# A change to a kernel

A Trainium2 kernel in Tile for eight cores. Each change is traced through the code before it is run; then its result is given, and at the end why.

## The inputs

From the reference program:

~~~python
kernel_name = 'mk_xattn_ffn_d1_seqx_r8_694b48'
~~~

The reference program's inputs, by name, type and shape, before any split over the cores:

~~~text
x: bfloat16 [8, 256, 128]
ctx_2048: bfloat16 [8, 512, 256]
L0_xattn_w_qkv: bfloat16 [384, 128]
L0_xattn_w_proj: bfloat16 [128, 128]
L0_xattn_b_proj: bfloat16 [128]
L0_ffn_conf_w: bfloat16 [8, 128]
L0_ffn_conf_b: bfloat16 [8]
L0_ffn_gate_w: bfloat16 [8, 512, 128]
L0_ffn_up_w: bfloat16 [8, 512, 128]
L0_ffn_down_w: bfloat16 [8, 128, 512]
L0_ffn_wealth: bfloat16 [8]
~~~

## The kernel

This version passes the check below.

~~~python
from concourse import mybir
from concourse.masks import make_identity
F32 = mybir.dt.float32
BF = mybir.dt.bfloat16
ACT = mybir.ActivationFunctionType
ALU = mybir.AluOpType
AX = mybir.AxisListType
GROUPS = [list(range(8))]
def input_shard_spec():
    d = ("core_a", "core_b", "hbm")
    return {
        "x": (d, None, None),
        "ctx_2048": (d, None, None),
        "L0_ffn_gate_w": (d, None, None),
        "L0_ffn_up_w": (d, None, None),
        "L0_ffn_down_w": (d, None, None),
    }
def kernel(tc, ins, outs):
    nc = tc.nc
    out = outs[0]
    x, ctx = ins["x"], ins["ctx_2048"]
    with (
        tc.sbuf_pool(name="const", bufs=1) as cp,
        tc.sbuf_pool(name="work", bufs=3) as wp,
        tc.sbuf_pool(name="pexp", bufs=4) as pp,
        tc.psum_pool(name="psS", bufs=2) as psS,
        tc.psum_pool(name="psA", bufs=2) as psA,
    ):
        x_sb = cp.tile([128, 2, 128], BF, name="x_sb")
        nc.sync.dma_start(out=x_sb[:], in_=x[0].rearrange("(t p) c -> p t c", p=128))
        wq_sb = cp.tile([128, 3, 128], BF, name="wq_sb")
        nc.scalar.dma_start(out=wq_sb[:], in_=ins["L0_xattn_w_qkv"][:, :].rearrange("(t p) c -> p t c", p=128))
        ctx_sb = cp.tile([128, 4, 256], BF, name="ctx_sb")
        nc.sync.dma_start(out=ctx_sb[:], in_=ctx[0].rearrange("(t p) c -> p t c", p=128))
        gw_sb = cp.tile([128, 4, 128], BF, name="gw_sb")
        uw_sb = cp.tile([128, 4, 128], BF, name="uw_sb")
        dw_sb = cp.tile([128, 512], BF, name="dw_sb")
        nc.sync.dma_start(out=gw_sb[:], in_=ins["L0_ffn_gate_w"][0].rearrange("(t p) c -> p t c", p=128))
        nc.scalar.dma_start(out=uw_sb[:], in_=ins["L0_ffn_up_w"][0].rearrange("(t p) c -> p t c", p=128))
        nc.sync.dma_start(out=dw_sb[:], in_=ins["L0_ffn_down_w"][0])
        wp_sb = cp.tile([128, 128], BF, name="wp_sb")
        nc.scalar.dma_start(out=wp_sb[:], in_=ins["L0_xattn_w_proj"][:, :])
        cw_sb = cp.tile([8, 128], BF, name="cw_sb")
        nc.sync.dma_start(out=cw_sb[:], in_=ins["L0_ffn_conf_w"][:, :])
        bp_sb = cp.tile([128, 128], BF, name="bp_sb")
        nc.sync.dma_start(out=bp_sb[:], in_=ins["L0_xattn_b_proj"][:].partition_broadcast(128))
        cb_sb = cp.tile([128, 8], BF, name="cb_sb")
        nc.sync.dma_start(out=cb_sb[:], in_=ins["L0_ffn_conf_b"][:].partition_broadcast(128))
        we_sb = cp.tile([128, 8], BF, name="we_sb")
        nc.sync.dma_start(out=we_sb[:], in_=ins["L0_ffn_wealth"][:].partition_broadcast(128))
        ident = cp.tile([128, 128], BF, name="ident")
        make_identity(nc, ident[:])
        neghalf = cp.tile([128, 2], F32, name="neghalf")
        nc.gpsimd.memset(neghalf[:], -0.5)
        maskf = cp.tile([128, 16, 128], BF, name="maskf")
        msk = cp.tile([128, 16], F32, name="msk")
        nc.vector.tensor_reduce(out=msk[:], in_=ident[:].rearrange("p (h d) -> p h d", d=8), axis=AX.X, op=ALU.add)
        nc.vector.tensor_copy(out=maskf[:], in_=msk[:].unsqueeze(2).to_broadcast([128, 16, 128]))
        vx = cp.tile([128, 6, 16, 9], BF, name="vx")
        nc.gpsimd.memset(vx[:], 1.0)
        iota8 = cp.tile([128, 8], F32, name="iota8")
        nc.gpsimd.iota(iota8[:], pattern=[[1, 8]], base=0, channel_multiplier=0, allow_small_or_imprecise_dtypes=True)
        nc.gpsimd.tensor_copy(out=vx[:, 0:4, :, 0:8], in_=ctx_sb[:, :, 128:256].rearrange("p t (h d) -> p t h d", d=8))
        def layernorm(src, dst, ntile, tag):
            st = wp.tile([128, ntile, 6], F32, name="st", tag="st" + tag)
            mv = wp.tile([128, ntile, 2], F32, name="mv", tag="mv" + tag)
            for t in range(ntile):
                nc.vector.bn_stats(out=st[:, t, :], in_=src[:, t, :])
            for t in range(ntile):
                nc.vector.bn_aggr(out=mv[:, t, :], in_=st[:, t, :])
            ve = wp.tile([128, ntile], F32, name="ve", tag="ve" + tag)
            nc.gpsimd.tensor_scalar(out=ve[:], in0=mv[:, :, 1], scalar1=1e-5, scalar2=None, op0=ALU.add)
            rs = wp.tile([128, ntile], F32, name="rs", tag="rs" + tag)
            nc.gpsimd.tensor_tensor(out=rs[:], in0=ve[:], in1=neghalf[:, 0:ntile], op=ALU.pow)
            for t in range(ntile):
                nc.vector.tensor_scalar(out=dst[:, t, :], in0=src[:, t, :], scalar1=mv[:, t, 0:1], scalar2=rs[:, t:t + 1], op0=ALU.subtract, op1=ALU.mult)
        xn = cp.tile([128, 2, 128], BF, name="xn")
        layernorm(x_sb, xn, 2, "a")
        wqT = cp.tile([128, 3, 128], BF, name="wqT")
        ps = psA.tile([128, 3, 128], BF, name="pst", tag="a")
        for t in range(3):
            nc.tensor.transpose(ps[:, t, :], wq_sb[:, t, :], ident[:])
        nc.scalar.copy(out=wqT[:], in_=ps[:])
        kT = cp.tile([128, 768], BF, name="kT")
        ps = psA.tile([128, 4, 128], BF, name="pst", tag="a")
        for t in range(4):
            nc.tensor.transpose(ps[:, t, :], ctx_sb[:, t, 0:128], ident[:])
        nc.scalar.copy(out=kT[:, 0:512], in_=ps[:].rearrange("p a b -> p (a b)"))
        xnT = cp.tile([128, 256], BF, name="xnT")
        ps = psA.tile([128, 2, 128], BF, name="pst", tag="a")
        for t in range(2):
            nc.tensor.transpose(ps[:, t, :], xn[:, t, :], ident[:])
        nc.vector.tensor_copy(out=xnT[:], in_=ps[:].rearrange("p a b -> p (a b)"))
        qk = psA.tile([128, 2, 256], F32, name="qk", tag="a")
        nc.tensor.matmul(qk[:, 0, :], wqT[:, 0, :], xnT[:], start=True, stop=True)
        nc.tensor.matmul(qk[:, 1, :], wqT[:, 1, :], xnT[:], start=True, stop=True)
        qT = cp.tile([128, 256], BF, name="qT")
        nc.vector.tensor_copy(out=qT[:], in_=qk[:, 0, :])
        nc.vector.tensor_copy(out=kT[:, 512:768], in_=qk[:, 1, :])
        vs = psA.tile([128, 2, 128], F32, name="vs", tag="a")
        for t in range(2):
            nc.tensor.matmul(vs[:, t, :], xnT[:, t * 128:(t + 1) * 128], wqT[:, 2, :], start=True, stop=True)
        nc.vector.tensor_copy(out=vx[:, 4:6, :, 0:8], in_=vs[:].rearrange("p t (h d) -> p t h d", d=8))
        qblk = cp.tile([128, 2, 16, 128], BF, name="qblk")
        for t in range(2):
            for hq in range(4):
                nc.vector.tensor_tensor(
                    out=qblk[:, t, hq * 4:hq * 4 + 4, :],
                    in0=qT[:, t * 128:(t + 1) * 128].unsqueeze(1).to_broadcast([128, 4, 128]),
                    in1=maskf[:, hq * 4:hq * 4 + 4, :], op=ALU.mult)
        wT = cp.tile([128, 12, 128], BF, name="wT")
        wall = cp.tile([128, 8, 12, 128], BF, name="wall")
        for j, srcw in enumerate((gw_sb, uw_sb, dw_sb)):
            ps = psA.tile([128, 4, 128], BF, name="pst", tag="a")
            for t in range(4):
                s = srcw[:, t, :] if j < 2 else srcw[:, t * 128:(t + 1) * 128]
                nc.tensor.transpose(ps[:, t, :], s, ident[:])
            nc.vector.tensor_copy(out=wT[:, j * 4:j * 4 + 4, :], in_=ps[:])
        with tc.collective(replica_groups=GROUPS, shared_outs=[wall[:]], sems=1) as cc:
            cc.remote_dma_broadcast_einops(
                wall[:].rearrange("p r a b -> p r (a b)"), wT[:].rearrange("p a b -> p (a b)"), remote_sem=cc.sems[0], repeat="R p f -> S p R f")
            cc.wait_inc(cc.sems[0], 16, acquire=[wall[:]])
        wpT = cp.tile([128, 128], BF, name="wpT")
        cwT = cp.tile([128, 8], BF, name="cwT")
        ps = psA.tile([128, 2, 128], BF, name="pst", tag="a")
        nc.tensor.transpose(ps[:, 0, :], wp_sb[:], ident[:])
        nc.tensor.transpose(ps[:, 1, 0:8], cw_sb[:], ident[0:8, 0:8])
        nc.vector.tensor_copy(out=wpT[:], in_=ps[:, 0, :])
        nc.vector.tensor_copy(out=cwT[:], in_=ps[:, 1, 0:8])
        xb = cp.tile([128, 2, 128], F32, name="xb")
        for t in range(2):
            nc.gpsimd.tensor_tensor(out=xb[:, t, :], in0=x_sb[:, t, :], in1=bp_sb[:], op=ALU.add)
        SC = 8 ** -0.5
        x1 = cp.tile([128, 2, 128], F32, name="x1")
        x2 = cp.tile([128, 2, 128], BF, name="x2")
        x2T = cp.tile([128, 256], BF, name="x2T")
        comb = cp.tile([128, 2, 8], F32, name="comb")
        def s_unit(t, j):
            sp = psS.tile([128, 3, 512], F32, name="sp", tag="s")
            for b in range(3):
                u = 3 * j + b
                kt, hq = u // 4, u % 4
                nc.tensor.matmul(sp[:, b, :], kT[:, kt * 128:(kt + 1) * 128],
                                 qblk[:, t, hq * 4:hq * 4 + 4, :].rearrange("p a b -> p (a b)"), start=True, stop=True)
            pe = pp.tile([128, 3, 4, 128], BF, name="pe", tag="pe")
            nc.scalar.activation(out=pe[:].rearrange("p a b c -> p a (b c)"), in_=sp[:], func=ACT.Exp, scale=SC)
            return pe
        def pv_unit(o, pe, j):
            for b in range(3):
                u = 3 * j + b
                kt, hq = u // 4, u % 4
                for hh in range(4):
                    h = hq * 4 + hh
                    nc.tensor.matmul(o[:, h, :], pe[:, b, hh, :], vx[:, kt, h, :],
                                     start=(u == 0 and hh == 0), stop=(kt == 5), skip_group_check=True)
        for t in range(2):
            o = psA.tile([128, 16, 9], F32, name="o", tag="a")
            prev = None
            for j in range(8):
                pe = s_unit(t, j)
                if prev is not None:
                    pv_unit(o, prev, j - 1)
                prev = pe
            pv_unit(o, prev, 7)
            rd = wp.tile([128, 16], F32, name="rd")
            nc.vector.reciprocal(out=rd[:], in_=o[:, :, 8])
            a = wp.tile([128, 16, 8], BF, name="a")
            nc.vector.tensor_tensor(out=a[:], in0=o[:, :, 0:8], in1=rd[:].unsqueeze(2).to_broadcast([128, 16, 8]), op=ALU.mult)
            ps = psA.tile([128, 128], BF, name="pst", tag="a")
            nc.tensor.transpose(ps[:], a[:].rearrange("p h d -> p (h d)"), ident[:])
            aT = wp.tile([128, 128], BF, name="aT")
            nc.vector.tensor_copy(out=aT[:], in_=ps[:])
            pj = psA.tile([128, 128], F32, name="pj", tag="a")
            nc.tensor.matmul(pj[:], aT[:], wpT[:], start=True, stop=True)
            nc.vector.tensor_tensor(out=x1[:, t, :], in0=pj[:], in1=xb[:, t, :], op=ALU.add)
            layernorm(x1[:, t:t + 1, :], x2[:, t:t + 1, :], 1, "b")
            ps = psA.tile([128, 128], BF, name="pst", tag="a")
            nc.tensor.transpose(ps[:], x2[:, t, :], ident[:])
            nc.vector.tensor_copy(out=x2T[:, t * 128:(t + 1) * 128], in_=ps[:])
            lg = psA.tile([128, 8], F32, name="lg", tag="a")
            nc.tensor.matmul(lg[:], x2T[:, t * 128:(t + 1) * 128], cwT[:], start=True, stop=True)
            z = wp.tile([128, 8], F32, name="z")
            nc.vector.tensor_tensor(out=z[:], in0=lg[:], in1=cb_sb[:], op=ALU.add)
            nc.scalar.activation(out=z[:], in_=z[:], func=ACT.Exp, scale=-1.0)
            nc.vector.tensor_scalar(out=z[:], in0=z[:], scalar1=1.0, scalar2=None, op0=ALU.add)
            nc.vector.reciprocal(out=z[:], in_=z[:])
            nc.vector.tensor_tensor(out=z[:], in0=z[:], in1=we_sb[:], op=ALU.mult)
            m8 = wp.tile([128, 8], F32, name="m8")
            i8 = wp.tile([128, 8], mybir.dt.uint32, name="i8")
            nc.vector.max_with_indices(m8[:], i8[:], z[:])
            idf = wp.tile([128, 2], F32, name="idf")
            nc.vector.tensor_copy(out=idf[:], in_=i8[:, 0:2])
            e2 = wp.tile([128, 1], F32, name="e2")
            nc.vector.tensor_tensor(out=e2[:], in0=m8[:, 1:2], in1=m8[:, 0:1], op=ALU.subtract)
            nc.scalar.activation(out=e2[:], in_=e2[:], func=ACT.Exp)
            w12 = wp.tile([128, 2], F32, name="w12")
            nc.vector.tensor_scalar(out=w12[:, 0:1], in0=e2[:], scalar1=1.0, scalar2=None, op0=ALU.add)
            nc.vector.reciprocal(out=w12[:, 0:1], in_=w12[:, 0:1])
            nc.vector.tensor_tensor(out=w12[:, 1:2], in0=e2[:], in1=w12[:, 0:1], op=ALU.mult)
            c0 = wp.tile([128, 8], F32, name="c0")
            nc.vector.tensor_scalar(out=c0[:], in0=iota8[:], scalar1=idf[:, 0:1], scalar2=w12[:, 0:1], op0=ALU.is_equal, op1=ALU.mult)
            c1 = wp.tile([128, 8], F32, name="c1")
            nc.vector.tensor_scalar(out=c1[:], in0=iota8[:], scalar1=idf[:, 1:2], scalar2=w12[:, 1:2], op0=ALU.is_equal, op1=ALU.mult)
            nc.vector.tensor_tensor(out=comb[:, t, :], in0=c0[:], in1=c1[:], op=ALU.add)
        ob = cp.tile([128, 2, 128], BF, name="ob")
        for t in range(2):
            for e in range(8):
                gu = psS.tile([128, 3, 4, 128], F32, name="gu", tag="s")
                for half in range(2):
                    for c in range(4):
                        nc.tensor.matmul(gu[:, half, c, :], wall[:, e, half * 4 + c, :], x2T[:, t * 128:(t + 1) * 128], start=True, stop=True)
                sil = wp.tile([128, 4, 128], BF, name="sil")
                nc.scalar.activation(out=sil[:], in_=gu[:, 0], func=ACT.Silu)
                hh = wp.tile([128, 4, 128], BF, name="hh")
                nc.vector.tensor_tensor(out=hh[:], in0=gu[:, 1], in1=sil[:], op=ALU.mult)
                dn = psA.tile([128, 128], F32, name="dn", tag="a")
                for c in range(4):
                    nc.tensor.matmul(dn[:], hh[:, c, :], wall[:, e, 8 + c, :], start=(c == 0), stop=(c == 3))
                nc.vector.scalar_tensor_tensor(
                    out=(x1 if e < 7 else ob)[:, t, :], in0=dn[:], scalar=comb[:, t, e:e + 1], in1=x1[:, t, :], op0=ALU.mult, op1=ALU.add)
        every = cp.tile([128, 8, 256], BF, name="every")
        with tc.collective(replica_groups=GROUPS, shared_outs=[every[:]], sems=1) as cc:
            cc.remote_dma_broadcast_einops(every[:], ob[:].rearrange("p a b -> p (a b)"), remote_sem=cc.sems[0], repeat="R p f -> S p R f")
            cc.wait_inc(cc.sems[0], 16, acquire=[every[:]])
        nc.sync.dma_start(out=out[:, :, :].rearrange("b (t p) c -> p b t c", p=128), in_=every[:].rearrange("p b (t c) -> p b t c", t=2))
~~~

## The check

Each version is built for the chip and then run in the instruction-level simulator with its race detector on. The run must end, and the outputs must be finite and agree with the reference within bounds. A version can fail by a data race, a semaphore race, a deadlock, NaN or inf, wrong values, a read of memory that it has not written, or a refusal by the build. The simulator fills memory that was never written with NaN and refuses most reads of bytes that still belong to an earlier tile. Tile gives a tile its slot at its first write; tiles of one tag take their slots in the order in which the code first writes them, while other ready work may be reordered; a deadlock over slots is found when the kernel is built.

## Change 1, to the kernel above

~~~diff
--- before.py
+++ after.py
@@ -19,27 +19,29 @@
     nc = tc.nc
     out = outs[0]
     x, ctx = ins["x"], ins["ctx_2048"]
+    NI = 2
     with (
         tc.sbuf_pool(name="const", bufs=1) as cp,
         tc.sbuf_pool(name="work", bufs=3) as wp,
-        tc.sbuf_pool(name="pexp", bufs=4) as pp,
-        tc.psum_pool(name="psS", bufs=2) as psS,
+        tc.sbuf_pool(name="pexp", bufs=5) as pp,
+        tc.psum_pool(name="psS", bufs=3) as psS,
         tc.psum_pool(name="psA", bufs=2) as psA,
     ):
         x_sb = cp.tile([128, 2, 128], BF, name="x_sb")
-        nc.sync.dma_start(out=x_sb[:], in_=x[0].rearrange("(t p) c -> p t c", p=128))
+        for t in range(2):
+            nc.sync.dma_start(out=x_sb[:, t, :], in_=x[0, t * 128:(t + 1) * 128, :])
         wq_sb = cp.tile([128, 3, 128], BF, name="wq_sb")
         nc.scalar.dma_start(out=wq_sb[:], in_=ins["L0_xattn_w_qkv"][:, :].rearrange("(t p) c -> p t c", p=128))
         ctx_sb = cp.tile([128, 4, 256], BF, name="ctx_sb")
-        nc.sync.dma_start(out=ctx_sb[:], in_=ctx[0].rearrange("(t p) c -> p t c", p=128))
+        nc.scalar.dma_start(out=ctx_sb[:], in_=ctx[0].rearrange("(t p) c -> p t c", p=128))
         gw_sb = cp.tile([128, 4, 128], BF, name="gw_sb")
         uw_sb = cp.tile([128, 4, 128], BF, name="uw_sb")
         dw_sb = cp.tile([128, 512], BF, name="dw_sb")
         nc.sync.dma_start(out=gw_sb[:], in_=ins["L0_ffn_gate_w"][0].rearrange("(t p) c -> p t c", p=128))
-        nc.scalar.dma_start(out=uw_sb[:], in_=ins["L0_ffn_up_w"][0].rearrange("(t p) c -> p t c", p=128))
+        nc.sync.dma_start(out=uw_sb[:], in_=ins["L0_ffn_up_w"][0].rearrange("(t p) c -> p t c", p=128))
         nc.sync.dma_start(out=dw_sb[:], in_=ins["L0_ffn_down_w"][0])
         wp_sb = cp.tile([128, 128], BF, name="wp_sb")
-        nc.scalar.dma_start(out=wp_sb[:], in_=ins["L0_xattn_w_proj"][:, :])
+        nc.sync.dma_start(out=wp_sb[:], in_=ins["L0_xattn_w_proj"][:, :])
         cw_sb = cp.tile([8, 128], BF, name="cw_sb")
         nc.sync.dma_start(out=cw_sb[:], in_=ins["L0_ffn_conf_w"][:, :])
         bp_sb = cp.tile([128, 128], BF, name="bp_sb")
@@ -50,174 +52,255 @@
         nc.sync.dma_start(out=we_sb[:], in_=ins["L0_ffn_wealth"][:].partition_broadcast(128))
         ident = cp.tile([128, 128], BF, name="ident")
         make_identity(nc, ident[:])
-        neghalf = cp.tile([128, 2], F32, name="neghalf")
-        nc.gpsimd.memset(neghalf[:], -0.5)
         maskf = cp.tile([128, 16, 128], BF, name="maskf")
         msk = cp.tile([128, 16], F32, name="msk")
         nc.vector.tensor_reduce(out=msk[:], in_=ident[:].rearrange("p (h d) -> p h d", d=8), axis=AX.X, op=ALU.add)
         nc.vector.tensor_copy(out=maskf[:], in_=msk[:].unsqueeze(2).to_broadcast([128, 16, 128]))
         vx = cp.tile([128, 6, 16, 9], BF, name="vx")
-        nc.gpsimd.memset(vx[:], 1.0)
+        nc.gpsimd.memset(vx[:, :, :, 8:9], 1.0)
         iota8 = cp.tile([128, 8], F32, name="iota8")
         nc.gpsimd.iota(iota8[:], pattern=[[1, 8]], base=0, channel_multiplier=0, allow_small_or_imprecise_dtypes=True)
-        nc.gpsimd.tensor_copy(out=vx[:, 0:4, :, 0:8], in_=ctx_sb[:, :, 128:256].rearrange("p t (h d) -> p t h d", d=8))
-        def layernorm(src, dst, ntile, tag):
-            st = wp.tile([128, ntile, 6], F32, name="st", tag="st" + tag)
-            mv = wp.tile([128, ntile, 2], F32, name="mv", tag="mv" + tag)
-            for t in range(ntile):
-                nc.vector.bn_stats(out=st[:, t, :], in_=src[:, t, :])
-            for t in range(ntile):
-                nc.vector.bn_aggr(out=mv[:, t, :], in_=st[:, t, :])
-            ve = wp.tile([128, ntile], F32, name="ve", tag="ve" + tag)
-            nc.gpsimd.tensor_scalar(out=ve[:], in0=mv[:, :, 1], scalar1=1e-5, scalar2=None, op0=ALU.add)
-            rs = wp.tile([128, ntile], F32, name="rs", tag="rs" + tag)
-            nc.gpsimd.tensor_tensor(out=rs[:], in0=ve[:], in1=neghalf[:, 0:ntile], op=ALU.pow)
-            for t in range(ntile):
-                nc.vector.tensor_scalar(out=dst[:, t, :], in0=src[:, t, :], scalar1=mv[:, t, 0:1], scalar2=rs[:, t:t + 1], op0=ALU.subtract, op1=ALU.mult)
+        def ln_stats(src, tag):
+            st = wp.tile([128, 6], F32, name="st", tag="st" + tag)
+            mv = wp.tile([128, 2], F32, name="mv", tag="mv" + tag)
+            rs = wp.tile([128, 1], F32, name="rs", tag="rs" + tag)
+            nc.vector.bn_stats(out=st[:], in_=src)
+            nc.vector.bn_aggr(out=mv[:], in_=st[:])
+            nc.gpsimd.tensor_scalar(out=rs[:], in0=mv[:, 1:2], scalar1=1e-5, scalar2=-0.5, op0=ALU.add, op1=ALU.pow)
+            return mv, rs
+        def ln_apply(src, dst, mv, rs):
+            nc.vector.tensor_scalar(out=dst, in0=src, scalar1=mv[:, 0:1], scalar2=rs[:], op0=ALU.subtract, op1=ALU.mult)
         xn = cp.tile([128, 2, 128], BF, name="xn")
-        layernorm(x_sb, xn, 2, "a")
         wqT = cp.tile([128, 3, 128], BF, name="wqT")
-        ps = psA.tile([128, 3, 128], BF, name="pst", tag="a")
+        kT = cp.tile([128, 768], BF, name="kT")
+        xnT = cp.tile([128, 256], BF, name="xnT")
+        qT = cp.tile([128, 256], BF, name="qT")
+        qblk = cp.tile([128, 2, 16, 128], BF, name="qblk")
+        def xn_transpose(t):
+            ps = psA.tile([128, 128], BF, name="pst", tag="a")
+            nc.tensor.transpose(ps[:], xn[:, t, :], ident[:])
+            nc.vector.tensor_copy(out=xnT[:, t * 128:(t + 1) * 128], in_=ps[:])
+        def q_proj(t):
+            qk = psA.tile([128, 128], F32, name="qk", tag="a")
+            nc.tensor.matmul(qk[:], wqT[:, 0, :], xnT[:, t * 128:(t + 1) * 128], start=True, stop=True)
+            nc.vector.tensor_copy(out=qT[:, t * 128:(t + 1) * 128], in_=qk[:])
+        def q_block(t, hq, eng):
+            eng.tensor_tensor(
+                out=qblk[:, t, hq * 4:hq * 4 + 4, :],
+                in0=qT[:, t * 128:(t + 1) * 128].unsqueeze(1).to_broadcast([128, 4, 128]),
+                in1=maskf[:, hq * 4:hq * 4 + 4, :], op=ALU.mult)
+        mv0, rs0 = ln_stats(x_sb[:, 0, :], "a")
+        mv1, rs1 = ln_stats(x_sb[:, 1, :], "a")
+        ln_apply(x_sb[:, 0, :], xn[:, 0, :], mv0, rs0)
+        ps = psS.tile([128, 3, 128], BF, name="pst", tag="s")
         for t in range(3):
             nc.tensor.transpose(ps[:, t, :], wq_sb[:, t, :], ident[:])
         nc.scalar.copy(out=wqT[:], in_=ps[:])
-        kT = cp.tile([128, 768], BF, name="kT")
-        ps = psA.tile([128, 4, 128], BF, name="pst", tag="a")
+        xn_transpose(0)
+        ln_apply(x_sb[:, 1, :], xn[:, 1, :], mv1, rs1)
+        q_proj(0)
+        ps = psS.tile([128, 4, 128], BF, name="pst", tag="s")
         for t in range(4):
             nc.tensor.transpose(ps[:, t, :], ctx_sb[:, t, 0:128], ident[:])
         nc.scalar.copy(out=kT[:, 0:512], in_=ps[:].rearrange("p a b -> p (a b)"))
-        xnT = cp.tile([128, 256], BF, name="xnT")
-        ps = psA.tile([128, 2, 128], BF, name="pst", tag="a")
-        for t in range(2):
-            nc.tensor.transpose(ps[:, t, :], xn[:, t, :], ident[:])
-        nc.vector.tensor_copy(out=xnT[:], in_=ps[:].rearrange("p a b -> p (a b)"))
-        qk = psA.tile([128, 2, 256], F32, name="qk", tag="a")
-        nc.tensor.matmul(qk[:, 0, :], wqT[:, 0, :], xnT[:], start=True, stop=True)
-        nc.tensor.matmul(qk[:, 1, :], wqT[:, 1, :], xnT[:], start=True, stop=True)
-        qT = cp.tile([128, 256], BF, name="qT")
-        nc.vector.tensor_copy(out=qT[:], in_=qk[:, 0, :])
-        nc.vector.tensor_copy(out=kT[:, 512:768], in_=qk[:, 1, :])
-        vs = psA.tile([128, 2, 128], F32, name="vs", tag="a")
-        for t in range(2):
-            nc.tensor.matmul(vs[:, t, :], xnT[:, t * 128:(t + 1) * 128], wqT[:, 2, :], start=True, stop=True)
-        nc.vector.tensor_copy(out=vx[:, 4:6, :, 0:8], in_=vs[:].rearrange("p t (h d) -> p t h d", d=8))
-        qblk = cp.tile([128, 2, 16, 128], BF, name="qblk")
-        for t in range(2):
-            for hq in range(4):
-                nc.vector.tensor_tensor(
-                    out=qblk[:, t, hq * 4:hq * 4 + 4, :],
-                    in0=qT[:, t * 128:(t + 1) * 128].unsqueeze(1).to_broadcast([128, 4, 128]),
-                    in1=maskf[:, hq * 4:hq * 4 + 4, :], op=ALU.mult)
+        for hq in range(4):
+            q_block(0, hq, nc.vector)
+        nc.gpsimd.tensor_copy(out=vx[:, 0:4, :, 0:8], in_=ctx_sb[:, :, 128:256].rearrange("p t (h d) -> p t h d", d=8))
+        SC = 8 ** -0.5
+        x1 = cp.tile([128, 2, 128], F32, name="x1")
+        x2 = cp.tile([128, 2, 128], BF, name="x2")
+        x2T = cp.tile([128, 256], BF, name="x2T")
+        comb = cp.tile([128, 2, 8], F32, name="comb")
+        xb = cp.tile([128, 2, 128], F32, name="xb")
+        ob = cp.tile([128, 2, 128], BF, name="ob")
         wT = cp.tile([128, 12, 128], BF, name="wT")
         wall = cp.tile([128, 8, 12, 128], BF, name="wall")
-        for j, srcw in enumerate((gw_sb, uw_sb, dw_sb)):
+        wpT = cp.tile([128, 128], BF, name="wpT")
+        cwT = cp.tile([128, 8], BF, name="cwT")
+        def s_unit(t, j):
+            sp = psS.tile([128, 2, 512], F32, name="sp", tag="s")
+            for b in range(2):
+                u = 2 * j + b
+                kt, hq = u // 4, u % 4
+                nc.tensor.matmul(sp[:, b, :], kT[:, kt * 128:(kt + 1) * 128],
+                                 qblk[:, t, hq * 4:hq * 4 + 4, :].rearrange("p a b -> p (a b)"), start=True, stop=True)
+            pe = pp.tile([128, 2, 4, 128], BF, name="pe", tag="pe")
+            nc.scalar.activation(out=pe[:].rearrange("p a b c -> p a (b c)"), in_=sp[:], func=ACT.Exp, scale=SC)
+            return pe
+        def pv_unit(o, pe, j):
+            for b in range(2):
+                u = 2 * j + b
+                kt, hq = u // 4, u % 4
+                for hh in range(4):
+                    h = hq * 4 + hh
+                    nc.tensor.matmul(o[:, h, :], pe[:, b, hh, :], vx[:, kt, h, :],
+                                     start=(u == 0 and hh == 0), stop=(kt == 5), skip_group_check=True)
+        def self_kv():
+            xn_transpose(1)
+            qk = psA.tile([128, 256], F32, name="qk", tag="a")
+            nc.tensor.matmul(qk[:], wqT[:, 1, :], xnT[:], start=True, stop=True)
+            nc.vector.tensor_copy(out=kT[:, 512:768], in_=qk[:])
+            vs = psA.tile([128, 2, 128], F32, name="vs", tag="a")
+            for t in range(2):
+                nc.tensor.matmul(vs[:, t, :], xnT[:, t * 128:(t + 1) * 128], wqT[:, 2, :], start=True, stop=True)
+            nc.vector.tensor_copy(out=vx[:, 4:6, :, 0:8], in_=vs[:].rearrange("p t (h d) -> p t h d", d=8))
+        def q_second():
+            q_proj(1)
+            for hq in range(4):
+                q_block(1, hq, nc.vector)
+        def wtrans(j):
+            srcw = (gw_sb, uw_sb, dw_sb)[j]
             ps = psA.tile([128, 4, 128], BF, name="pst", tag="a")
             for t in range(4):
                 s = srcw[:, t, :] if j < 2 else srcw[:, t * 128:(t + 1) * 128]
                 nc.tensor.transpose(ps[:, t, :], s, ident[:])
             nc.vector.tensor_copy(out=wT[:, j * 4:j * 4 + 4, :], in_=ps[:])
-        with tc.collective(replica_groups=GROUPS, shared_outs=[wall[:]], sems=1) as cc:
-            cc.remote_dma_broadcast_einops(
-                wall[:].rearrange("p r a b -> p r (a b)"), wT[:].rearrange("p a b -> p (a b)"), remote_sem=cc.sems[0], repeat="R p f -> S p R f")
-            cc.wait_inc(cc.sems[0], 16, acquire=[wall[:]])
-        wpT = cp.tile([128, 128], BF, name="wpT")
-        cwT = cp.tile([128, 8], BF, name="cwT")
-        ps = psA.tile([128, 2, 128], BF, name="pst", tag="a")
-        nc.tensor.transpose(ps[:, 0, :], wp_sb[:], ident[:])
-        nc.tensor.transpose(ps[:, 1, 0:8], cw_sb[:], ident[0:8, 0:8])
-        nc.vector.tensor_copy(out=wpT[:], in_=ps[:, 0, :])
-        nc.vector.tensor_copy(out=cwT[:], in_=ps[:, 1, 0:8])
-        xb = cp.tile([128, 2, 128], F32, name="xb")
-        for t in range(2):
-            nc.gpsimd.tensor_tensor(out=xb[:, t, :], in0=x_sb[:, t, :], in1=bp_sb[:], op=ALU.add)
-        SC = 8 ** -0.5
-        x1 = cp.tile([128, 2, 128], F32, name="x1")
-        x2 = cp.tile([128, 2, 128], BF, name="x2")
-        x2T = cp.tile([128, 256], BF, name="x2T")
-        comb = cp.tile([128, 2, 8], F32, name="comb")
-        def s_unit(t, j):
-            sp = psS.tile([128, 3, 512], F32, name="sp", tag="s")
-            for b in range(3):
-                u = 3 * j + b
-                kt, hq = u // 4, u % 4
-                nc.tensor.matmul(sp[:, b, :], kT[:, kt * 128:(kt + 1) * 128],
-                                 qblk[:, t, hq * 4:hq * 4 + 4, :].rearrange("p a b -> p (a b)"), start=True, stop=True)
-            pe = pp.tile([128, 3, 4, 128], BF, name="pe", tag="pe")
-            nc.scalar.activation(out=pe[:].rearrange("p a b c -> p a (b c)"), in_=sp[:], func=ACT.Exp, scale=SC)
-            return pe
-        def pv_unit(o, pe, j):
-            for b in range(3):
-                u = 3 * j + b
-                kt, hq = u // 4, u % 4
-                for hh in range(4):
-                    h = hq * 4 + hh
-                    nc.tensor.matmul(o[:, h, :], pe[:, b, hh, :], vx[:, kt, h, :],
-                                     start=(u == 0 and hh == 0), stop=(kt == 5), skip_group_check=True)
-        for t in range(2):
-            o = psA.tile([128, 16, 9], F32, name="o", tag="a")
-            prev = None
-            for j in range(8):
-                pe = s_unit(t, j)
-                if prev is not None:
-                    pv_unit(o, prev, j - 1)
-                prev = pe
-            pv_unit(o, prev, 7)
-            rd = wp.tile([128, 16], F32, name="rd")
-            nc.vector.reciprocal(out=rd[:], in_=o[:, :, 8])
-            a = wp.tile([128, 16, 8], BF, name="a")
-            nc.vector.tensor_tensor(out=a[:], in0=o[:, :, 0:8], in1=rd[:].unsqueeze(2).to_broadcast([128, 16, 8]), op=ALU.mult)
-            ps = psA.tile([128, 128], BF, name="pst", tag="a")
-            nc.tensor.transpose(ps[:], a[:].rearrange("p h d -> p (h d)"), ident[:])
-            aT = wp.tile([128, 128], BF, name="aT")
-            nc.vector.tensor_copy(out=aT[:], in_=ps[:])
-            pj = psA.tile([128, 128], F32, name="pj", tag="a")
-            nc.tensor.matmul(pj[:], aT[:], wpT[:], start=True, stop=True)
-            nc.vector.tensor_tensor(out=x1[:, t, :], in0=pj[:], in1=xb[:, t, :], op=ALU.add)
-            layernorm(x1[:, t:t + 1, :], x2[:, t:t + 1, :], 1, "b")
-            ps = psA.tile([128, 128], BF, name="pst", tag="a")
-            nc.tensor.transpose(ps[:], x2[:, t, :], ident[:])
-            nc.vector.tensor_copy(out=x2T[:, t * 128:(t + 1) * 128], in_=ps[:])
-            lg = psA.tile([128, 8], F32, name="lg", tag="a")
-            nc.tensor.matmul(lg[:], x2T[:, t * 128:(t + 1) * 128], cwT[:], start=True, stop=True)
-            z = wp.tile([128, 8], F32, name="z")
-            nc.vector.tensor_tensor(out=z[:], in0=lg[:], in1=cb_sb[:], op=ALU.add)
-            nc.scalar.activation(out=z[:], in_=z[:], func=ACT.Exp, scale=-1.0)
-            nc.vector.tensor_scalar(out=z[:], in0=z[:], scalar1=1.0, scalar2=None, op0=ALU.add)
-            nc.vector.reciprocal(out=z[:], in_=z[:])
-            nc.vector.tensor_tensor(out=z[:], in0=z[:], in1=we_sb[:], op=ALU.mult)
-            m8 = wp.tile([128, 8], F32, name="m8")
-            i8 = wp.tile([128, 8], mybir.dt.uint32, name="i8")
-            nc.vector.max_with_indices(m8[:], i8[:], z[:])
-            idf = wp.tile([128, 2], F32, name="idf")
-            nc.vector.tensor_copy(out=idf[:], in_=i8[:, 0:2])
-            e2 = wp.tile([128, 1], F32, name="e2")
-            nc.vector.tensor_tensor(out=e2[:], in0=m8[:, 1:2], in1=m8[:, 0:1], op=ALU.subtract)
-            nc.scalar.activation(out=e2[:], in_=e2[:], func=ACT.Exp)
-            w12 = wp.tile([128, 2], F32, name="w12")
-            nc.vector.tensor_scalar(out=w12[:, 0:1], in0=e2[:], scalar1=1.0, scalar2=None, op0=ALU.add)
-            nc.vector.reciprocal(out=w12[:, 0:1], in_=w12[:, 0:1])
-            nc.vector.tensor_tensor(out=w12[:, 1:2], in0=e2[:], in1=w12[:, 0:1], op=ALU.mult)
-            c0 = wp.tile([128, 8], F32, name="c0")
-            nc.vector.tensor_scalar(out=c0[:], in0=iota8[:], scalar1=idf[:, 0:1], scalar2=w12[:, 0:1], op0=ALU.is_equal, op1=ALU.mult)
-            c1 = wp.tile([128, 8], F32, name="c1")
-            nc.vector.tensor_scalar(out=c1[:], in0=iota8[:], scalar1=idf[:, 1:2], scalar2=w12[:, 1:2], op0=ALU.is_equal, op1=ALU.mult)
-            nc.vector.tensor_tensor(out=comb[:, t, :], in0=c0[:], in1=c1[:], op=ALU.add)
-        ob = cp.tile([128, 2, 128], BF, name="ob")
-        for t in range(2):
-            for e in range(8):
-                gu = psS.tile([128, 3, 4, 128], F32, name="gu", tag="s")
-                for half in range(2):
-                    for c in range(4):
-                        nc.tensor.matmul(gu[:, half, c, :], wall[:, e, half * 4 + c, :], x2T[:, t * 128:(t + 1) * 128], start=True, stop=True)
-                sil = wp.tile([128, 4, 128], BF, name="sil")
+        def wgather():
+            with tc.collective(replica_groups=GROUPS, shared_outs=[wall[:]], sems=1) as cc:
+                cc.remote_dma_broadcast_einops(
+                    wall[:].rearrange("p r a b -> p r (a b)"), wT[:].rearrange("p a b -> p (a b)"), remote_sem=cc.sems[0], repeat="R p f -> S p R f")
+                cc.wait_inc(cc.sems[0], 16, acquire=[wall[:]])
+        def small_trans():
+            ps = psA.tile([128, 2, 128], BF, name="pst", tag="a")
+            nc.tensor.transpose(ps[:, 0, :], wp_sb[:], ident[:])
+            nc.tensor.transpose(ps[:, 1, 0:8], cw_sb[:], ident[0:8, 0:8])
+            nc.vector.tensor_copy(out=wpT[:], in_=ps[:, 0, :])
+            nc.vector.tensor_copy(out=cwT[:], in_=ps[:, 1, 0:8])
+            for t in range(2):
+                nc.gpsimd.tensor_tensor(out=xb[:, t, :], in0=x_sb[:, t, :], in1=bp_sb[:], op=ALU.add)
+        def chain(t, o):
+            S = {}
+            def c0():
+                rd = wp.tile([128, 16], F32, name="rd")
+                nc.vector.reciprocal(out=rd[:], in_=o[:, :, 8])
+                a = wp.tile([128, 16, 8], BF, name="a")
+                nc.vector.tensor_tensor(out=a[:], in0=o[:, :, 0:8], in1=rd[:].unsqueeze(2).to_broadcast([128, 16, 8]), op=ALU.mult)
+                ps = psA.tile([128, 128], BF, name="pst", tag="a")
+                nc.tensor.transpose(ps[:], a[:].rearrange("p h d -> p (h d)"), ident[:])
+                S["aT"] = aT = wp.tile([128, 128], BF, name="aT")
+                nc.vector.tensor_copy(out=aT[:], in_=ps[:])
+            def c1():
+                pj = psA.tile([128, 128], F32, name="pj", tag="a")
+                nc.tensor.matmul(pj[:], S["aT"][:], wpT[:], start=True, stop=True)
+                nc.vector.tensor_tensor(out=x1[:, t, :], in0=pj[:], in1=xb[:, t, :], op=ALU.add)
+                mv, rs = ln_stats(x1[:, t, :], "b")
+                ln_apply(x1[:, t, :], x2[:, t, :], mv, rs)
+            def c2():
+                ps = psA.tile([128, 128], BF, name="pst", tag="a")
+                nc.tensor.transpose(ps[:], x2[:, t, :], ident[:])
+                nc.vector.tensor_copy(out=x2T[:, t * 128:(t + 1) * 128], in_=ps[:])
+            def c3():
+                lg = psA.tile([128, 8], F32, name="lg", tag="a")
+                nc.tensor.matmul(lg[:], x2T[:, t * 128:(t + 1) * 128], cwT[:], start=True, stop=True)
+                S["z"] = z = wp.tile([128, 8], F32, name="z")
+                nc.vector.tensor_tensor(out=z[:], in0=lg[:], in1=cb_sb[:], op=ALU.add)
+                nc.scalar.activation(out=z[:], in_=z[:], func=ACT.Tanh, scale=0.5)
+            def c4():
+                z = S["z"]
+                nc.vector.tensor_scalar(out=z[:], in0=z[:], scalar1=0.5, scalar2=0.5, op0=ALU.mult, op1=ALU.add)
+                nc.vector.tensor_tensor(out=z[:], in0=z[:], in1=we_sb[:], op=ALU.mult)
+                m8 = wp.tile([128, 8], F32, name="m8")
+                i8 = wp.tile([128, 8], mybir.dt.uint32, name="i8")
+                nc.vector.max_with_indices(m8[:], i8[:], z[:])
+                S["idf"] = idf = wp.tile([128, 2], F32, name="idf")
+                nc.vector.tensor_copy(out=idf[:], in_=i8[:, 0:2])
+                S["dl"] = dl = wp.tile([128, 2], F32, name="dl")
+                nc.vector.tensor_tensor(out=dl[:, 0:1], in0=m8[:, 0:1], in1=m8[:, 1:2], op=ALU.subtract)
+                nc.vector.tensor_tensor(out=dl[:, 1:2], in0=m8[:, 1:2], in1=m8[:, 0:1], op=ALU.subtract)
+                nc.scalar.activation(out=dl[:], in_=dl[:], func=ACT.Tanh, scale=0.5)
+            def c5():
+                dl, idf = S["dl"], S["idf"]
+                w12 = wp.tile([128, 2], F32, name="w12")
+                nc.vector.tensor_scalar(out=w12[:], in0=dl[:], scalar1=0.5, scalar2=0.5, op0=ALU.mult, op1=ALU.add)
+                c0_ = wp.tile([128, 8], F32, name="c0")
+                nc.vector.tensor_scalar(out=c0_[:], in0=iota8[:], scalar1=idf[:, 0:1], scalar2=w12[:, 0:1], op0=ALU.is_equal, op1=ALU.mult)
+                c1_ = wp.tile([128, 8], F32, name="c1")
+                nc.vector.tensor_scalar(out=c1_[:], in0=iota8[:], scalar1=idf[:, 1:2], scalar2=w12[:, 1:2], op0=ALU.is_equal, op1=ALU.mult)
+                nc.vector.tensor_tensor(out=comb[:, t, :], in0=c0_[:], in1=c1_[:], op=ALU.add)
+            return [c0, c1, c2, c3, c4, c5]
+        def f_gu(t, e):
+            gu = psS.tile([128, 2, 4, 128], F32, name="gu", tag="s")
+            for half in range(2):
+                for c in range(4):
+                    nc.tensor.matmul(gu[:, half, c, :], wall[:, e, half * 4 + c, :], x2T[:, t * 128:(t + 1) * 128], start=True, stop=True)
+            return gu
+        def f_act(gu, tanh):
+            sil = wp.tile([128, 4, 128], BF, name="sil")
+            hh = wp.tile([128, 4, 128], BF, name="hh")
+            if tanh:
+                nc.scalar.activation(out=sil[:], in_=gu[:, 0], func=ACT.Tanh, scale=0.5)
+                th = wp.tile([128, 4, 128], BF, name="th")
+                nc.vector.scalar_tensor_tensor(out=th[:], in0=sil[:], scalar=1.0, in1=gu[:, 0], op0=ALU.add, op1=ALU.mult)
+                nc.vector.scalar_tensor_tensor(out=hh[:], in0=gu[:, 1], scalar=0.5, in1=th[:], op0=ALU.mult, op1=ALU.mult)
+            else:
                 nc.scalar.activation(out=sil[:], in_=gu[:, 0], func=ACT.Silu)
-                hh = wp.tile([128, 4, 128], BF, name="hh")
                 nc.vector.tensor_tensor(out=hh[:], in0=gu[:, 1], in1=sil[:], op=ALU.mult)
-                dn = psA.tile([128, 128], F32, name="dn", tag="a")
-                for c in range(4):
-                    nc.tensor.matmul(dn[:], hh[:, c, :], wall[:, e, 8 + c, :], start=(c == 0), stop=(c == 3))
-                nc.vector.scalar_tensor_tensor(
-                    out=(x1 if e < 7 else ob)[:, t, :], in0=dn[:], scalar=comb[:, t, e:e + 1], in1=x1[:, t, :], op0=ALU.mult, op1=ALU.add)
+            return hh
+        def f_down(t, e, hh):
+            dn = psA.tile([128, 128], F32, name="dn", tag="a")
+            for c in range(4):
+                nc.tensor.matmul(dn[:], hh[:, c, :], wall[:, e, 8 + c, :], start=(c == 0), stop=(c == 3))
+            nc.vector.scalar_tensor_tensor(
+                out=(x1 if e < 7 else ob)[:, t, :], in0=dn[:], scalar=comb[:, t, e:e + 1], in1=x1[:, t, :], op0=ALU.mult, op1=ALU.add)
+        pre = {0: [self_kv], 1: [q_second], 2: [lambda: wtrans(0)], 3: [lambda: wtrans(1)], 4: [lambda: wtrans(2), wgather], 6: [small_trans]}
+        pes = {0: s_unit(0, 0), 1: s_unit(0, 1)}
+        self_kv()
+        o0 = None
+        for j in range(2, 12):
+            pes[j] = s_unit(0, j)
+            if j == 2:
+                q_second()
+                o0 = psA.tile([128, 16, 9], F32, name="o", tag="a")
+            elif j in pre:
+                for f in pre[j]:
+                    f()
+            pv_unit(o0, pes.pop(j - 2), j - 2)
+        pend = [(10, pes.pop(10)), (11, pes.pop(11))]
+        ch = chain(0, o0)
+        o1 = None
+        gq = {}
+        for j in range(12):
+            pes[j] = s_unit(1, j)
+            if pend:
+                jj, pe = pend.pop(0)
+                pv_unit(o0, pe, jj)
+            if j == 2:
+                ch[0]()
+                o1 = psA.tile([128, 16, 9], F32, name="o", tag="a")
+            if j >= 2:
+                pv_unit(o1, pes.pop(j - 2), j - 2)
+            if 3 <= j < 8:
+                ch[j - 2]()
+            if j in (6, 8) and NI:
+                e = (j - 6) // 2
+                gq[e] = f_act(f_gu(0, e), True)
+            if j in (8, 10) and NI:
+                e = (j - 8) // 2
+                f_down(0, e, gq[e])
+        ch1 = chain(1, o1)
+        units = [(0, e) for e in range(NI, 8)] + [(1, e) for e in range(8)]
+        n = len(units)
+        pv_unit(o1, pes.pop(10), 10)
+        gus, hhs = {}, {}
+        nxt_ch = 0
+        for k in range(n + 2):
+            if k < n:
+                t, e = units[k]
+                if t == 1:
+                    while nxt_ch < 6:
+                        ch1[nxt_ch]()
+                        nxt_ch += 1
+                gus[k] = f_gu(t, e)
+            if k == 0:
+                pv_unit(o1, pes.pop(11), 11)
+            if 1 <= k <= n:
+                hhs[k - 1] = f_act(gus.pop(k - 1), False)
+            if k >= 2:
+                t, e = units[k - 2]
+                f_down(t, e, hhs.pop(k - 2))
+            if nxt_ch < 6 and k >= 0:
+                ch1[nxt_ch]()
+                nxt_ch += 1
         every = cp.tile([128, 8, 256], BF, name="every")
         with tc.collective(replica_groups=GROUPS, shared_outs=[every[:]], sems=1) as cc:
             cc.remote_dma_broadcast_einops(every[:], ob[:].rearrange("p a b -> p (a b)"), remote_sem=cc.sems[0], repeat="R p f -> S p R f")
~~~

### Trace

1. The diff, hunk by hunk.
 - Pools: `pexp` goes from 4 to 5 buffers and `psS` from 2 to 3. The `x_sb` load is split in two, and several loads change queue.
 - `neghalf` goes, and `vx` is memset only in column 8. `layernorm` becomes `ln_stats` and `ln_apply`, with a gpsimd add/pow.
 - Setup: `xn_transpose`, `q_proj`, `q_block`; two transposes of `wq_sb` and `ctx_sb` move to tag "s".
 - Preparation becomes closures: `self_kv`, `q_second`, `wtrans(j)`, `wgather`, `small_trans`. The table `pre` places them by trip.
 - Score tiles shrink to two banks, with 12 trips per `t`. The tail becomes `chain`, and the FFN becomes `f_gu`, `f_act`, `f_down`, with `NI = 2` experts inside the second attention loop.

2. PSUM space. Tag "s" has its largest tile at `[128, 2, 512]` F32, 4096 bytes or 2 banks; `gu` is `[128, 2, 4, 128]` F32, the same. Three slots make 6 banks. Tag "a" takes at most one bank (`vs` is 1024 bytes, `o` is 576), and two slots make 2. The total is 8, exactly the 8 banks per partition that the Trainium skill's PSUM page gives.

3. SBUF. One more `pe` of 2 KiB after each shrinks from 3 KiB to 2 KiB: 5 x 2 = 10 against 4 x 3 = 12. The `th` tag adds 3 x 1 KiB. Growth is small.

4. `vx` initialisation. The memset is now `vx[:, :, :, 8:9]`. Do columns 0 to 7 have a writer in all six `t`? `vx[:, 0:4, :, 0:8]` comes from `ctx_sb` on gpsimd, and `vx[:, 4:6, :, 0:8]` from `vs` in `self_kv`. Column 8 keeps 1.0. All 9 columns are covered.

5. Layer norm. `rs` is (var + 1e-5) to the power -0.5 in one gpsimd `tensor_scalar`, SBUF in and out, which does not touch PSUM. `mv0`, `mv1`, `rs0`, `rs1` use two of three slots per tag. The removed `neghalf` has no remaining reader.

6. Which preparation closures run? The table reads:
 `pre = {0: [self_kv], 1: [q_second], 2: [lambda: wtrans(0)], 3: [lambda: wtrans(1)], 4: [lambda: wtrans(2), wgather], 6: [small_trans]}`.
 Before the loop, `pes = {0: s_unit(0, 0), 1: s_unit(0, 1)}` and then `self_kv()` by hand. The loop is `for j in range(2, 12)`, so keys 0 and 1 are never looked up. `self_kv` has been called directly, and `q_second` is called in trip 2.

7. Trip 2: `s_unit(0, 2)`, then `if j == 2:` runs `q_second()` and creates `o0`. The lookup is `elif j in pre:`, an alternative to that branch, so `pre[2]` is not consulted at j = 2. Trip 3 runs `wtrans(1)`; trip 4 runs `wtrans(2)` and then `wgather`; trip 5 has no key; trip 6 runs `small_trans`; trips 7 to 11 have no key.

8. Is `wtrans(0)` called elsewhere? The printed code has no other call of `wtrans`, and the second loop does not use `pre`. `wtrans(j)` writes `wT[:, j * 4:j * 4 + 4, :]`, so j = 1 writes 4 to 7 and j = 2 writes 8 to 11. `wT[:, 0:4, :]`, the transposed gate weights, has no writer. `gw_sb` is loaded and never read.

9. Who reads those bytes? `wgather` sends `wT[:].rearrange("p a b -> p (a b)")`, all 12 x 128 columns, 3072 bytes per partition; the first 1024 were never written. This holds on every core and schedule. `wT` is in the `const` pool under its own name with bufs=1, so no earlier tile supplied bytes there. The memory holds the simulator's NaN fill.

10. If the copy itself went through, `wall[:, e, 0:4, :]` would be NaN for all eight experts. `f_gu` with `half = 0` multiplies by `wall[:, e, c, :]`, so `gu[:, 0]`, then `sil`, `hh`, `dn`, `x1` and `ob` would be NaN. A NaN result would thus be the downstream sign of the same unwritten read.

11. Could the build stop first, over tag "a" slots? First writes in order: `pst`, `qk`, then `self_kv`'s `pst`, `qk`, `vs`, then `q_second`'s `qk`, then `o0`, then `wtrans(1)`, `wtrans(2)`, `small_trans`. While `o0` holds one slot, the others rotate through the second, each freed by a vector copy that does not depend on a later tile. In the second loop the last `o0` writes are at j = 0 and j = 1 through `pend`. `ch[0]()` at j = 2 reads `o0` and takes its `pst` in the other slot, and `o1` is first written afterwards, in the slot `o0` frees. From j = 3 `pj`, `pst`, `lg` and `dn` rotate beside `o1`. No cycle.

12. The tail. At k = 0 `pv_unit(o1, ..., 11)` precedes `ch1[0]()`. Steps k = 0 to 5 run all six pieces of `ch1`, and the first t = 1 unit is k = 6, after `x2T` and `comb` for t = 1. The first `f_down` is at k = 2, when `o1` has already been read by c0. No cycle.

13. Tag "s" and `pe`. At j = 6 the order is `sp(1,6)`, then `gu`; each `sp` frees after its Exp, and each `gu` after `hh`. At most two `gu` are live in the tail. Live `pe` tiles peak at four in second-loop trip 1: (0,11) or its predecessor, (1,0), (1,1); five slots suffice.

14. Operand legality in `f_act`. Each `scalar_tensor_tensor` has one PSUM tensor (`gu[:, 0]` or `gu[:, 1]`) and one SBUF tensor, within the skill's limit of one PSUM tensor input. `th` is x(1 + tanh(x/2)), and 0.5 times that is SiLU. The weights 0.5 + 0.5 tanh(d/2) equal the two-way softmax.

15. Accumulation in `o`. Only u = 0, hh = 0 starts, which clears the bits of the whole bank; the other heads then overwrite on first touch, and other tiles of tag "a" sit in the other bank. Sound.

16. Weighing. One fault is certain on every schedule: `wT[:, 0:4, :]` is sent by the weight broadcast without having been written, because the `elif` skips `pre[2]`. It is met at the broadcast's source read, before any NaN can reach an activation or an output. The forecast is a read of unwritten memory, with NaN as the less likely label for the same cause.

Verdict before the run: it reads memory that it has not written, or goes out of bounds (chance of passing: 2 in 100).

### Result

The version was refused by the build.

~~~text
AssertionError: tensor_scalar on nc.gpsimd: op0=add and op1=pow must each be one of bypass, add, subtract, mult, max, min, is_equal, is_gt, is_ge, is_le, is_lt, the Pool engine's TENSOR_SCALAR op set (neuron-cc: NCC_IXCG966 "Instruction engine check failed (Pool)"; a bit-vector op pair is a Vector-engine-only form there, NCC_IBIR766). not_equal and the bit-vector ops run on nc.vector.tensor_scalar; divide, pow, mod and abs_max on neither engine's tensor_scalar
~~~

## Why change 1 failed

Another version passed the same check. Against the failing version:

~~~diff
--- before.py
+++ after.py
@@ -52,6 +52,8 @@
         nc.sync.dma_start(out=we_sb[:], in_=ins["L0_ffn_wealth"][:].partition_broadcast(128))
         ident = cp.tile([128, 128], BF, name="ident")
         make_identity(nc, ident[:])
+        neghalf = cp.tile([128, 1], F32, name="neghalf")
+        nc.gpsimd.memset(neghalf[:], -0.5)
         maskf = cp.tile([128, 16, 128], BF, name="maskf")
         msk = cp.tile([128, 16], F32, name="msk")
         nc.vector.tensor_reduce(out=msk[:], in_=ident[:].rearrange("p (h d) -> p h d", d=8), axis=AX.X, op=ALU.add)
@@ -66,7 +68,8 @@
             rs = wp.tile([128, 1], F32, name="rs", tag="rs" + tag)
             nc.vector.bn_stats(out=st[:], in_=src)
             nc.vector.bn_aggr(out=mv[:], in_=st[:])
-            nc.gpsimd.tensor_scalar(out=rs[:], in0=mv[:, 1:2], scalar1=1e-5, scalar2=-0.5, op0=ALU.add, op1=ALU.pow)
+            nc.vector.tensor_scalar(out=mv[:, 1:2], in0=mv[:, 1:2], scalar1=1e-5, scalar2=None, op0=ALU.add)
+            nc.gpsimd.tensor_tensor(out=rs[:], in0=mv[:, 1:2], in1=neghalf[:], op=ALU.pow)
             return mv, rs
         def ln_apply(src, dst, mv, rs):
             nc.vector.tensor_scalar(out=dst, in0=src, scalar1=mv[:, 0:1], scalar2=rs[:], op0=ALU.subtract, op1=ALU.mult)
@@ -242,7 +245,7 @@
                 nc.tensor.matmul(dn[:], hh[:, c, :], wall[:, e, 8 + c, :], start=(c == 0), stop=(c == 3))
             nc.vector.scalar_tensor_tensor(
                 out=(x1 if e < 7 else ob)[:, t, :], in0=dn[:], scalar=comb[:, t, e:e + 1], in1=x1[:, t, :], op0=ALU.mult, op1=ALU.add)
-        pre = {0: [self_kv], 1: [q_second], 2: [lambda: wtrans(0)], 3: [lambda: wtrans(1)], 4: [lambda: wtrans(2), wgather], 6: [small_trans]}
+        pre = {3: [lambda: wtrans(0)], 4: [lambda: wtrans(1)], 5: [lambda: wtrans(2), wgather], 7: [small_trans]}
         pes = {0: s_unit(0, 0), 1: s_unit(0, 1)}
         self_kv()
         o0 = None
~~~

The build rejects the new line in `ln_stats`:

`nc.gpsimd.tensor_scalar(out=rs[:], in0=mv[:, 1:2], scalar1=1e-5, scalar2=-0.5, op0=ALU.add, op1=ALU.pow)`

The deciding rule comes from the message: on `nc.gpsimd`, both ops of a `tensor_scalar` must belong to the Pool engine's TENSOR_SCALAR set. `add` is in that set and `pow` is not; the message adds that `pow` runs on neither engine's `tensor_scalar`. The first traced call, `mv0, rs0 = ln_stats(x_sb[:, 0, :], "a")`, comes before any attention work, so the assertion stops the build before the skipped `wtrans(0)` can matter.

The passing kernel kept the two operations apart. Its `tensor_scalar` did only `op0=ALU.add`, and the power was `nc.gpsimd.tensor_tensor(... in1=neghalf[:, 0:ntile], op=ALU.pow)`, another instruction. The change fused them.

The repair restores `neghalf`, adds 1e-5 on `nc.vector`, and takes the power with `nc.gpsimd.tensor_tensor`. That cures the fault: the refused form is gone and the arithmetic is the same.

On a chip. The build refuses this version, so no program exists and nothing reaches a chip.

The trace in hindsight. Step 5 went wrong. It described "one gpsimd `tensor_scalar`, SBUF in and out, which does not touch PSUM" and checked memory only, assuming the op pair was legal. The diff showed the warning: an accepted `tensor_scalar` with `add` and a separate `tensor_tensor` with `pow` and `neghalf` were merged into a form used nowhere in the passing kernel. The exact op set is printed only in the message. Step 14 checked operands in `f_act` but did not return to this one.

Steps 6 to 10 found a separate fault: `elif j in pre` skips `pre[2]`, so `wT[:, 0:4, :]` has no writer. The build never reached it, so its outcome is not run. The passing version lacks it: `pre` now starts at key 3, with `wtrans(0)` there.

Step 13 miscounts. At its peak, when a new tile is made before the old one is used, `pend` holds (0,10) and (0,11) with (1,0): three; later peaks are also three. Five slots still suffice.

To carry over. When a change fuses two accepted instructions into one `tensor_scalar`, check each of `op0` and `op1` against the op set of the engine that issues it, as well as the operands' memory. `pow` accepted in a gpsimd `tensor_tensor` does not make it legal in `tensor_scalar`.
